# A change to a kernel

A Trainium2 kernel in raw Bass. Each change is traced through the code before it is run; then its result is given, and at the end why.

## The inputs

From the reference program:

~~~python
kernel_name = 'mk_dlrm_tower_d1_rec_r8_8f63c8'
~~~

The reference program's inputs, by name, type and shape:

~~~text
r_dense_features: float32 [2048, 128]
ids: int32 [2048, 26]
tbl_0: float32 [1250, 128]
tbl_1: float32 [1000, 128]
tbl_2: float32 [1250, 128]
tbl_3: float32 [12500, 128]
tbl_4: float32 [1250, 128]
tbl_5: float32 [1000, 128]
tbl_6: float32 [125000, 128]
tbl_7: float32 [1000, 128]
tbl_8: float32 [1250, 128]
tbl_9: float32 [1000, 128]
tbl_10: float32 [12500, 128]
tbl_11: float32 [1250, 128]
tbl_12: float32 [1250, 128]
tbl_13: float32 [1250, 128]
tbl_14: float32 [1250, 128]
tbl_15: float32 [1250, 128]
tbl_16: float32 [1250, 128]
tbl_17: float32 [1000, 128]
tbl_18: float32 [1250, 128]
tbl_19: float32 [1250, 128]
tbl_20: float32 [1000, 128]
tbl_21: float32 [1250, 128]
tbl_22: float32 [1000, 128]
tbl_23: float32 [12500, 128]
tbl_24: float32 [1000, 128]
tbl_25: float32 [1000, 128]
W_top1: float32 [607, 512]
b_top1: float32 [512]
W_top2: float32 [512, 256]
b_top2: float32 [256]
W_top3: float32 [256, 1]
~~~

## The kernel

This version passes the check below. Lines that stand in the diff are not repeated here, as marked.

~~~python
from contextlib import ExitStack
import numpy as np
import concourse.bass as bass
from concourse import mybir
F32, F32R, I32 = mybir.dt.float32, mybir.dt.float32r, mybir.dt.int32
ALU = mybir.AluOpType
P = 128
BATCH, D, FEATURES = 2048, 128, 26
TILES = BATCH // P
PER_BLOCK = 2
BLOCKS = TILES // PER_BLOCK
LAST = BLOCKS - 1
COLS = PER_BLOCK * P
VECTORS = FEATURES + 1
HALF = (VECTORS - 1) // 2
PAIRS = VECTORS * HALF
# ... lines 17 to 22 stand in the diff
N_ROW, N_PRODUCT = len(ROW_FEATURES), len(PRODUCT_FEATURES)
SLOT_VECTORS = [0] + [f + 1 for f in ROW_FEATURES] + [f + 1 for f in PRODUCT_FEATURES]
PRODUCT_SLOT = 1 + N_ROW
TABLE_ROWS = 1000
CHUNKS = -(-TABLE_ROWS // P)
ROWS_K = TABLE_ROWS // CHUNKS
ROWS_SPRAY = ROWS_K - ROWS_K % 16
HOT = 3
HIGH, LOW = range(2)
SPREAD = 2
SPREADS = N_PRODUCT // SPREAD
SPREAD_PLACES = 2
FIRST_IDS = [(0, 1), (1, N_PRODUCT)]
PART_PAIRS = [(HIGH, HIGH), (HIGH, LOW), (LOW, HIGH)]
GROUPS = [list(range(a, min(a + 4, PRODUCT_SLOT))) for a in range(0, PRODUCT_SLOT, 4)]
N_GROUPS = len(GROUPS)
EVEN_GROUPS, ODD_GROUPS = (N_GROUPS + 1) // 2, N_GROUPS // 2
IN_QUAD = 4
QUADS = P // IN_QUAD
PER_BANK = 4
FILLS = QUADS // PER_BANK
DOT_BANKS = 3
SQUARE = IN_QUAD * VECTORS
WRAPPED = VECTORS + HALF
SPRAY = 32
WRAP_SPRAY = 16
MARGIN = SPRAY - VECTORS
F_PER_K = P // HALF
K_PAIRS = F_PER_K * HALF
K_TILES = 1 + PAIRS // K_PAIRS
# ... lines 53 to 59 stand in the diff
    at = {}
    for a in range(VECTORS):
        for b in range(a + 1, VECTORS):
            at[a, b] = D + len(at)
    rows = []
    for f in range(VECTORS):
        for k in range(1, HALF + 1):
            pair = SLOT_VECTORS[f], SLOT_VECTORS[(f + k) % VECTORS]
            rows.append(at[min(pair), max(pair)])
    return rows
def build(nc, dense, ids, ids_by_feature, tables, W1, b1, W2, b2, W3, y):
    with ExitStack() as ctx:
        def sb(name, shape, dt=F32):
            return ctx.enter_context(nc.sbuf_tensor(name, shape, dt))
        def sb_split(name, shape):
            with nc.sbuf_tensor("whole_" + name, shape, F32) as whole:
                pass
            low = sb("low_" + name, shape, F32R)
            return whole, [sb("high_" + name, shape, F32R), low]
        def sem(name):
            return ctx.enter_context(nc.semaphore(name))
        def bank(name):
            return ctx.enter_context(nc.psum_tensor(name, [P, 512], F32))
        all_ids = sb("all_ids", [P, TILES, N_ROW], I32)
        tile_ids = sb("tile_ids", [P, PER_BLOCK, N_ROW], I32)
# ... lines 85 to 92 stand in the diff
        combined = sb("combined", [P, PER_BLOCK, P, VECTORS])
        with nc.sbuf_tensor("high_hidden1", [P, LAYER1, COLS], F32R) as high_hidden1:
            pass
        ahead = sb("ahead", [P, N_PRODUCT, P])
        with nc.sbuf_tensor("first_ids", [P, N_PRODUCT, COLS], I32) as first_ids:
            pass
        dots = sb("dots", [P, SQUARE, PER_BLOCK * QUADS])
        with nc.sbuf_tensor("whole_hidden0", [P, K_TILES, COLS], F32) as whole0:
            pass
        low_hidden0 = sb("low_hidden0", [P, K_TILES, COLS], F32R)
        high_dense = sb("high_dense", [P, COLS], F32R)
        with nc.sbuf_tensor("hidden2", [P, LAYER2, PER_BLOCK, P], F32) as hidden2:
            pass
        high_pairs = sb("high_pairs", [P, HIDDEN_LOADS, COLS], F32R)
        def hidden0(part, rows_k, k):
            if part == LOW:
                return low_hidden0[0:rows_k, k, :]
            return high_dense[:] if k == 0 else high_pairs[0:rows_k, k - 1, :]
        with nc.sbuf_tensor("whole_hidden1", [P, LAYER1, COLS], F32) as whole1:
            pass
        hidden1 = [high_hidden1, sb("low_hidden1", [P, LAYER1, COLS], F32R)]
        whole_w1, w1 = sb_split("w1", [P, K_TILES, H1])
        whole_w2, w2 = sb_split("w2", [P, LAYER1, H2])
        w3 = sb("w3", [P, LAYER2])
        bias1 = sb("bias1", [P, LAYER1])
# ... lines 118 to 133 stand in the diff
        weights_loaded = sem("weights_loaded")
# ... lines 135 to 142 stand in the diff
        hidden1_may_split = sem("hidden1_may_split")
        hidden1_high = sem("hidden1_high")
        hidden1_split = sem("hidden1_split")
        dense_high = sem("dense_high")
        table_loaded = [sem(f"table_loaded{n}") for n in range(N_PRODUCT)]
        high_part_made = sem("high_part_made")
        table_split = sem("table_split")
        identity_cleared = sem("identity_cleared")
        constants_ready = sem("constants_ready")
        tile_may_start = sem("tile_may_start")
        ids_copied = sem("ids_copied")
        tile_ids_ready = sem("tile_ids_ready")
        gathered = [[sem(f"gathered{u}_{g}") for g in range(N_GROUPS)] for u in range(PER_BLOCK)]
        dense_loaded = [sem(f"dense_loaded{u}") for u in range(PER_BLOCK)]
        one_hot_ready = sem("one_hot_ready")
        half_used = sem("half_used")
        product_done = sem("product_done")
        product_copied = sem("product_copied")
        ahead_moved = sem("ahead_moved")
        turned_done = sem("turned_done")
        even_copied = sem("even_copied")
        odd_copied = sem("odd_copied")
        dense_kept = sem("dense_kept")
        dots_done = sem("dots_done")
        dots_copied = sem("dots_copied")
        dots_may_change = sem("dots_may_change")
        scratch_stored = sem("scratch_stored")
        hidden_loaded = [sem(f"hidden_loaded{k}") for k in range(HIDDEN_LOADS)]
        scratch_left = sem("scratch_left")
        layer_done = sem("layer_done")
        layer_copied = sem("layer_copied")
        y_stored = sem("y_stored")
        block = ctx.enter_context(nc.Block())
        TURNS = PER_BLOCK * N_GROUPS
# ... lines 177 to 188 stand in the diff
                sp.dma_start(rows[:, u, 0:1, :],
                             dense_by_tile[:, bass.ds(m * PER_BLOCK + u, 1), :]).then_inc(dense_loaded[u], 16)
            def load_spread_ids(m, q):
                i = q % SPREAD_PLACES
                sp.dma_start(spread_ids[:, i], ids_by_feature[bass.ds(m, 1), q * SPREAD:(q + 1) * SPREAD, :].rearrange(
                    "m f s -> m (f s)").to_broadcast([P, SPREAD * COLS]).rearrange(
                    "p (f s) -> p f s", f=SPREAD)).then_inc(spread_loaded[i], 16)
            def load_first_ids(i):
                a, b = FIRST_IDS[i]
                sp.dma_start(first_ids[:, a:b, :], ids_by_feature[0:1, a:b, :].rearrange(
                    "m f s -> m (f s)").to_broadcast([P, (b - a) * COLS]).rearrange(
                    "p (f s) -> p f s", f=b - a)).then_inc(first_ids_loaded[i], 16)
            def load_table(n):
                t = tables[PRODUCT_FEATURES[n]]
# ... lines 203 to 214 stand in the diff
                    load_spread_ids(m + q // SPREADS, q % SPREADS)
# ... lines 216 to 226 stand in the diff
                    before = MARGIN if j == IN_QUAD - 1 else 0
                    a, r, c = VECTORS * j - before, MARGIN - before, VECTORS * j
                    sp.dma_start(scratch[r:r + SPRAY, 1:VECTORS, j, s],
                                 dots[a:a + SPRAY, c + 1:c + VECTORS, s]).then_inc(scratch_stored, 16)
# ... lines 231 to 250 stand in the diff
            load_first_ids(1)
            for n in range(1, N_PRODUCT):
                load_table(n)
            load_dense(0, 0)
# ... lines 255 to 261 stand in the diff
                sp.dma_start(bias2[:], b2.rearrange("(k p) -> p k", p=P)).then_inc(weights_loaded, 16)
            next_dense(0, 0)
# ... lines 264 to 285 stand in the diff
        def _(pool):
            def gather_tile(m, u, first):
                if not first:
                    pool.wait_ge(turned_done, (m - 1) * TURNS + (u + 1) * N_GROUPS)
                    pool.sem_inc(tile_may_start, 1)
                nc.gpsimd.tensor_copy(tile_ids[:, u, :], all_ids[:, bass.ds(m * PER_BLOCK + u, 1), :].rearrange(
                    "p t f -> p (t f)")).then_inc(ids_copied, 1)
                pool.wait_ge(ids_copied, m * PER_BLOCK + u + 1)
                pool.sem_inc(tile_ids_ready, 1)
                for g, slots in enumerate(GROUPS):
                    for slot in slots:
                        if slot == 0:
                            continue
                        f = ROW_FEATURES[slot - 1]
                        nc.gpsimd.indirect_dma_start(
                            rows[:, u, slot, :], None, tables[f][:, :],
                            bass.IndirectOffsetOnAxis(ap=tile_ids[:, u, slot - 1:slot], axis=0)).then_inc(gathered[u][g], 16)
            nc.gpsimd.memset(identity[:], 0.0).then_inc(identity_cleared, 1)
            nc.gpsimd.iota(chunk_row[:], pattern=[[1, CHUNKS]], base=0, channel_multiplier=CHUNKS,
                           allow_small_or_imprecise_dtypes=True).then_inc(constants_ready, 1)
            pool.wait_ge(identity_cleared, 1)
            nc.gpsimd.affine_select(out=identity[:], in_=identity[:], compare_op=ALU.not_equal, fill=1.0, base=0,
                                    pattern=[[-1, P]], channel_multiplier=1).then_inc(constants_ready, 1)
            pool.wait_ge(ids_loaded, 16)
            for u in range(PER_BLOCK):
                gather_tile(0, u, True)
            with pool.Fori(1, BLOCKS) as m:
                for u in range(PER_BLOCK):
                    gather_tile(m, u, False)
        @block.tensor
        def _(pe):
            def look_up_products(m, first):
                for n in range(N_PRODUCT):
                    pe.wait_ge(one_hot_ready, m * N_PRODUCT + n + 1)
                    if first:
                        pe.wait_ge(table_split, n + 1)
                    if n >= 2:
                        pe.wait_ge(product_copied, m * N_PRODUCT + n - 1)
                    for c in range(CHUNKS):
                        for part in (HIGH, LOW):
                            last = nc.tensor.matmul(looked_up[n % 2][:, 0:COLS], parts[part][0:ROWS_K, n, c, :],
                                                    one_hot[0:ROWS_K, n % HOT, c, :],
                                                    start=(c == 0 and part == HIGH),
                                                    stop=(c == CHUNKS - 1 and part == LOW))
                        if c == CHUNKS // 2 - 1:
                            last.then_inc(half_used, 1)
                    last.then_inc(product_done, 1)
            def turn_tile(m, u, products, first=False):
                if not first:
                    pe.wait_ge(dots_copied, (m * PER_BLOCK + u) * FILLS)
                pe.wait_ge(dense_loaded[u], (m + 1) * 16)
                for g, slots in enumerate(GROUPS):
                    if g == 2:
                        pe.wait_ge(product_copied, products)
                    pe.wait_ge(gathered[u][g], (m + 1) * 16 * (len(slots) - (g == 0)))
                    for q, slot in enumerate(slots):
                        last = nc.tensor.transpose(group_bank[g][:, q * P:(q + 1) * P], rows[:, u, slot, :], identity[:])
                    last.then_inc(turned_done, 1)
            def dot_tile(m, u):
                pe.wait_ge(even_copied, (m * PER_BLOCK + u + 1) * EVEN_GROUPS)
                pe.wait_ge(odd_copied, (m * PER_BLOCK + u + 1) * ODD_GROUPS)
                if u == 0:
                    pe.wait_ge(product_copied, (m + 1) * N_PRODUCT)
                else:
                    pe.wait_ge(ahead_moved, m + 1)
                for b in range(FILLS):
                    if b >= DOT_BANKS:
                        pe.wait_ge(dots_copied, m * DOT_FILLS + u * FILLS + b - DOT_BANKS + 1)
                    for q in range(PER_BANK):
                        at = (b * PER_BANK + q) * IN_QUAD
                        quad = combined[:, u, at:at + IN_QUAD, :].rearrange("d j s -> d (j s)")
                        last = nc.tensor.matmul(dot_bank[b % DOT_BANKS][0:SQUARE, q * SQUARE:(q + 1) * SQUARE], quad, quad,
                                                start=True, stop=True)
# ... lines 359 to 413 stand in the diff
                last.then_inc(layer_done, 1)
            look_up_products(0, True)
            turn_tile(0, 0, N_PRODUCT, True)
            dot_tile(0, 0)
            turn_tile(0, 1, N_PRODUCT)
            dot_tile(0, 1)
            look_up_products(1, False)
            def steady(m, first):
                turn_tile(m, 0, (m + 1) * N_PRODUCT)
                if not first:
                    layer2(m - 2)
                dot_tile(m, 0)
                if not first:
                    layer3(m - 2)
                look_up_products(m + 1, False)
                turn_tile(m, 1, (m + 2) * N_PRODUCT)
                layer1(m - 1, first, outs=FIRST_OUTS)
                dot_tile(m, 1)
                layer1(m - 1, first, outs=LAST_OUTS)
            steady(1, True)
            with pe.Fori(2, LAST) as m:
# ... lines 435 to 452 stand in the diff
            return (combined[:, u, :, slots[0]:slots[0] + n],
                    group_bank[g][:, 0:n * P].rearrange("d (s p) -> d p s", s=n))
        @block.scalar
        def _(act):
            def copy_products(m, features=range(N_PRODUCT)):
                for n in features:
                    act.wait_ge(product_done, m * N_PRODUCT + n + 1)
                    nc.scalar.copy(combined[:, 0, :, PRODUCT_SLOT + n], looked_up[n % 2][:, 0:P])
                    nc.scalar.copy(ahead[:, n, :], looked_up[n % 2][:, P:COLS]).then_inc(product_copied, 1)
            def move_ahead(m, products):
                act.wait_ge(product_copied, products)
                act.sem_inc(dots_may_change, 1)
                nc.scalar.copy(combined[:, 1, :, PRODUCT_SLOT:VECTORS],
                               ahead[:].rearrange("d n p -> d p n")).then_inc(ahead_moved, 1)
            def copy_turned(m, u):
                for g in range(1, N_GROUPS, 2):
                    act.wait_ge(turned_done, m * TURNS + u * N_GROUPS + g + 1)
                    to, of = group_views(u, g)
                    nc.scalar.copy(to, of).then_inc(odd_copied, 1)
            def copy_dots(m, u, first):
                if u == 0 and not first:
                    act.wait_ge(scratch_stored, m * SCRATCH_STORES * 16)
                    act.sem_inc(dots_may_change, 1)
                for b in range(FILLS):
                    act.wait_ge(dots_done, m * DOT_FILLS + u * FILLS + b + 1)
                    at = u * QUADS + b * PER_BANK
# ... lines 479 to 501 stand in the diff
                nc.scalar.copy(parts[HIGH][0:ROWS_K, n, :, :], whole_tables[0:ROWS_K, n, :, :]).then_inc(high_part_made, 1)
            copy_products(0)
            move_ahead(0, N_PRODUCT)
            act.wait_ge(weights_loaded, WEIGHT_LOADS * 16)
            nc.scalar.copy(w2[HIGH][:], whole_w2[:]).then_inc(weights_high, 1)
            copy_turned(0, 0)
            act.wait_ge(one_hot_ready, N_PRODUCT)
            copy_dots(0, 0, True)
            nc.scalar.copy(w1[HIGH][0:K_PAIRS, 1:K_TILES, :], whole_w1[0:K_PAIRS, 1:K_TILES, :]).then_inc(weights_high, 1)
            act.wait_ge(weights_folded, 1)
            nc.scalar.copy(w1[HIGH][:, 0, :], whole_w1[:, 0, :]).then_inc(weights_high, 1)
            copy_turned(0, 1)
            act.wait_ge(even_copied, EVEN_GROUPS + 1)
            high_dense_parts()
            copy_dots(0, 1, True)
            copy_products(1)
            move_ahead(1, 2 * N_PRODUCT)
            def steady(m):
                copy_turned(m, 0)
                copy_dots(m, 0, False)
                copy_products(m + 1, range(SPLIT_AFTER))
                split_pairs(m - 1)
                copy_products(m + 1, range(SPLIT_AFTER, N_PRODUCT))
# ... lines 525 to 539 stand in the diff
                dve.wait_ge(table_loaded[n], 32)
                dve.wait_ge(high_part_made, n + 1)
                nc.vector.tensor_tensor(parts[LOW][0:ROWS_K, n, :, :], whole_tables[0:ROWS_K, n, :, :],
                                        parts[HIGH][0:ROWS_K, n, :, :], ALU.subtract).then_inc(table_split, 1)
            def make_one_hots(m, n, first):
                q = n // SPREAD
                i = q % SPREAD_PLACES
                of = first_ids[:, n, :] if first else spread_ids[:, i, n % SPREAD, :]
                if first and n < len(FIRST_IDS):
                    dve.wait_ge(first_ids_loaded[n], 16)
                elif not first and n % SPREAD == 0:
                    dve.wait_ge(spread_loaded[i], ((m - 1) * (SPREADS // SPREAD_PLACES) + q // SPREAD_PLACES + 1) * 16)
                if n < HOT and not first:
                    dve.wait_ge(product_done, m * N_PRODUCT)
                for c in range(CHUNKS):
                    if n >= HOT and c == 0:
                        dve.wait_ge(half_used, m * N_PRODUCT + n - HOT + 1)
                    if n >= HOT and c == CHUNKS // 2:
                        dve.wait_ge(product_done, m * N_PRODUCT + n - HOT + 1)
                    last = nc.vector.tensor_scalar(one_hot[:, n % HOT, c, :], of,
                                                   chunk_row[:, c:c + 1], None, ALU.is_equal)
                last.then_inc(one_hot_ready, 1)
            def copy_turned(m, u, first=False):
                if u == 0 and not first:
                    dve.wait_ge(dense_kept, m)
                for g in range(0, N_GROUPS, 2):
                    dve.wait_ge(turned_done, m * TURNS + u * N_GROUPS + g + 1)
                    to, of = group_views(u, g)
                    nc.vector.tensor_copy(to, of).then_inc(even_copied, 1)
            def keep_dense(m, first):
# ... lines 570 to 621 stand in the diff
                make_low_part(n)
            copy_turned(0, 0, True)
            for n in range(HOT):
                make_one_hots(1, n, False)
            dve.wait_ge(weights_loaded, WEIGHT_LOADS * 16)
            nc.vector.tensor_tensor(whole_w1[:, 0, :], whole_w1[:, 0, :], w1_again, ALU.add).then_inc(weights_folded, 1)
            copy_turned(0, 1)
            keep_dense(0, True)
            dve.wait_ge(weights_high, WEIGHT_SPLITS)
            nc.vector.tensor_tensor(w2[LOW][:], whole_w2[:], w2[HIGH][:], ALU.subtract).then_inc(weights_split, 1)
            nc.vector.tensor_tensor(w1[LOW][0:K_PAIRS, 1:K_TILES, :], whole_w1[0:K_PAIRS, 1:K_TILES, :],
                                    w1[HIGH][0:K_PAIRS, 1:K_TILES, :], ALU.subtract).then_inc(weights_split, 1)
            nc.vector.tensor_tensor(w1[LOW][:, 0, :], whole_w1[:, 0, :], w1[HIGH][:, 0, :],
                                    ALU.subtract).then_inc(weights_split, 1)
            for n in range(HOT, N_PRODUCT):
                make_one_hots(1, n, False)
            def steady(m, first):
                copy_turned(m, 0)
                if not first:
                    relu_layer2(m - 2)
                for n in range(HOT):
                    make_one_hots(m + 1, n, False)
                if not first:
                    copy_y(m - 2)
                for n in range(HOT, N_PRODUCT):
                    make_one_hots(m + 1, n, False)
                low_pairs(m - 1)
                copy_turned(m, 1)
                relu_layer1(m - 1)
                keep_dense(m, False)
                low_hidden1(m - 1, LAYER1 - 1)
            steady(1, True)
            with dve.Fori(2, LAST) as m:
                steady(m, False)
            copy_turned(LAST, 0)
# ... lines 657 to 674 stand in the diff
    import concourse.bacc as bacc
    from concourse.bass_utils import run_bass_kernel_spmd as run
    nc = bacc.Bacc("TRN2", target_bir_lowering=False, num_devices=1)
    order = list(range(D)) + pair_rows() + list(range(D + PAIRS, D + PAIRS + D))
    arrays, args = {}, {}
    for name in _INS:
        a = np.asarray(inputs[name])
        if name == 'W_top1':
            a = a[np.array(order)]
        if name == 'ids':
            a = a[:, ROW_FEATURES]
        a = np.ascontiguousarray(a)
        arrays["in_" + name] = a
        args[name] = nc.dram_tensor("in_" + name, a.shape, mybir.dt.from_np(a.dtype), kind="ExternalInput").ap()
    a = np.asarray(inputs['ids'])[:, PRODUCT_FEATURES].reshape(P, BLOCKS, PER_BLOCK, N_PRODUCT)
    a = np.ascontiguousarray(a.transpose(1, 3, 2, 0).reshape(BLOCKS, N_PRODUCT, COLS))
    arrays["in_ids_by_feature"] = a
    by_feature = nc.dram_tensor("in_ids_by_feature", a.shape, mybir.dt.from_np(a.dtype), kind="ExternalInput").ap()
    y = nc.dram_tensor("out_y", (BATCH, 1), F32, kind="ExternalOutput").ap()
    build(nc, args['r_dense_features'], args['ids'], by_feature, [args[f'tbl_{i}'] for i in range(FEATURES)],
          args['W_top1'], args['b_top1'], args['W_top2'], args['b_top2'], args['W_top3'], y)
    return run(nc, [arrays], core_ids=[0]).results[0]["out_y"]
~~~

## The check

Each version is built for the chip and then run in the instruction-level simulator with its race detector on. The run must end, and the outputs must be finite and agree with the reference within bounds. A version can fail by a data race, a semaphore race, a deadlock, NaN or inf, wrong values, a read of memory that it has not written, or a refusal by the build. The simulator fills memory that was never written with NaN and refuses most reads of bytes that still belong to an earlier tile.

## Change 1, to the kernel above

~~~diff
--- before.py
+++ after.py
@@ -17,6 +17,7 @@
 H1, H2 = 512, 256
 LAYER1, LAYER2 = H1 // P, H2 // P
 LAYERS = LAYER1 + LAYER2 + 1
+BOTH = list(range(PER_BLOCK))
 FIRST_OUTS, LAST_OUTS = range(1), range(1, LAYER1)
 PRODUCT_FEATURES = [1, 5, 7, 9, 17, 20, 22, 24]
 ROW_FEATURES = [f for f in range(FEATURES) if f not in PRODUCT_FEATURES]
@@ -53,7 +54,6 @@
 SCRATCH_STORES = 2 * IN_QUAD
 HIDDEN_LOADS = K_TILES - 1
 WEIGHT_LOADS = 7
-AGAIN_LOADS = 4
 WEIGHT_SPLITS = 3
 SPLIT_AFTER = 5
 def pair_rows():
@@ -85,8 +85,6 @@
         spread_ids = sb("spread_ids", [P, SPREAD_PLACES, SPREAD, COLS], I32)
         rows = sb("rows", [P, PER_BLOCK, PRODUCT_SLOT, D])
         whole_tables, parts = sb_split("tables", [P, N_PRODUCT, CHUNKS, D])
-        with nc.sbuf_tensor("last_weights", [P, HOT * CHUNKS * COLS], F32) as last_weights:
-            pass
         one_hot = sb("one_hot", [P, HOT, CHUNKS, COLS], F32R)
         chunk_row = sb("chunk_row", [P, CHUNKS])
         identity = sb("identity", [P, P])
@@ -118,16 +116,12 @@
         bias2 = sb("bias2", [P, LAYER2])
         y_sb = sb("y_sb", [P, TILES])
         w1_again = whole1[:].rearrange("p k s -> p (k s)")[:, 0:H1]
-        last_w1 = last_weights[:, 0:K_TILES * H1].rearrange("p (k n) -> p k n", k=K_TILES)
-        last_w1_again = last_weights[:, K_TILES * H1:(K_TILES + 1) * H1]
-        last_w2 = last_weights[:, (K_TILES + 1) * H1:(K_TILES + 1) * H1 + LAYER1 * H2].rearrange("p (k n) -> p k n", k=LAYER1)
         scratch = nc.dram_tensor("scratch", (MARGIN + SPRAY, WRAPPED, IN_QUAD, PER_BLOCK * QUADS), F32).ap()
         turned = [bank(f"turned{i}") for i in range(2)]
         looked_up = [bank(f"looked_up{i}") for i in range(2)]
         dot_bank = [bank("dot_bank0"), bank("dot_bank1"), turned[1]]
         group_bank = [turned[0], turned[1], looked_up[0], looked_up[1], dot_bank[0]]
         mlp_bank = [bank(f"mlp_bank{i}") for i in range(2)]
-        layer1_bank = mlp_bank + looked_up
         ids_loaded = sem("ids_loaded")
         first_ids_loaded = [sem(f"first_ids_loaded{i}") for i in range(len(FIRST_IDS))]
         spread_loaded = [sem(f"spread_loaded{i}") for i in range(SPREAD_PLACES)]
@@ -135,8 +129,6 @@
         weights_folded = sem("weights_folded")
         weights_high = sem("weights_high")
         weights_split = sem("weights_split")
-        last_weights_loaded = sem("last_weights_loaded")
-        last_weights_folded = sem("last_weights_folded")
         pairs_may_split = sem("pairs_may_split")
         pairs_high = sem("pairs_high")
         pairs_split = sem("pairs_split")
@@ -177,12 +169,8 @@
         DOT_FILLS = PER_BLOCK * FILLS
         ids_by_tile = ids.rearrange("(p t) f -> p t f", t=TILES)
         dense_by_tile = dense.rearrange("(p t) d -> p t d", t=TILES)
-        def columns(ap, only):
-            if only is None:
-                return ap
-            return ap.rearrange("k (j u i) -> k u j i", j=IN_QUAD, u=PER_BLOCK)[:, only]
-        def tile_columns(ap, only):
-            return ap[:, 0:COLS] if only is None else ap[:, 0:P]
+        def tile_columns(ap, u):
+            return ap.rearrange("k (j u i) -> k u j i", j=IN_QUAD, u=PER_BLOCK)[:, u]
         @block.sync
         def _(sp):
             def load_dense(m, u):
@@ -203,12 +191,6 @@
                 t = t.rearrange("(p c) d -> p c d", c=CHUNKS)
                 for a, b in ((0, ROWS_SPRAY), (ROWS_SPRAY, ROWS_K)):
                     sp.dma_start(whole_tables[a:b, n, :, :], t[a:b]).then_inc(table_loaded[n], 16)
-            def load_weights(to_w1, to_again, to_w2, loaded):
-                sp.dma_start(to_w1[:, 0, :], W1[0:D, :]).then_inc(loaded, 16)
-                sp.dma_start(to_again, W1[D + PAIRS:D + PAIRS + D, :]).then_inc(loaded, 16)
-                sp.dma_start(to_w1[0:K_PAIRS, 1:K_TILES, :],
-                             W1[D:D + PAIRS, :].rearrange("(k p) n -> p k n", p=K_PAIRS)).then_inc(loaded, 16)
-                sp.dma_start(to_w2, W2.rearrange("(k p) n -> p k n", p=P)).then_inc(loaded, 16)
             def next_spread_ids(m, spreads):
                 for q in spreads:
                     sp.wait_ge(one_hot_ready, m * N_PRODUCT + (q - SPREAD_PLACES + 1) * SPREAD)
@@ -216,11 +198,11 @@
             def next_dense(m, u):
                 sp.wait_ge(turned_done, m * TURNS + (u + 1) * N_GROUPS)
                 load_dense(m + 1, u)
-            def through_scratch(n, fills, first, only):
-                s = slice(0, PER_BLOCK * QUADS) if only is None else slice(only * QUADS, (only + 1) * QUADS)
+            def store_dots(m, tiles, fills, first=False):
+                s = slice(tiles[0] * QUADS, (tiles[-1] + 1) * QUADS)
                 if not first:
                     for k in range(HIDDEN_LOADS):
-                        sp.wait_ge(hidden_loaded[k], n * 16)
+                        sp.wait_ge(hidden_loaded[k], m * 16)
                         sp.sem_inc(scratch_left, 1)
                 sp.wait_ge(dots_copied, fills)
                 for j in range(IN_QUAD):
@@ -231,20 +213,16 @@
                     a, r = VECTORS * (j + 1) - WRAP_SPRAY, MARGIN + VECTORS - WRAP_SPRAY
                     sp.dma_start(scratch[r:r + WRAP_SPRAY, VECTORS:WRAPPED, j, s],
                                  dots[a:a + WRAP_SPRAY, c:c + HALF, s]).then_inc(scratch_stored, 16)
-                sp.wait_ge(scratch_stored, (n + 1) * SCRATCH_STORES * 16)
-                if not first:
-                    sp.wait_ge(layer_done, (n - 1) * LAYERS + LAYER1)
+            def load_pairs(m, stores, first=False):
+                sp.wait_ge(scratch_stored, stores * SCRATCH_STORES * 16)
+                if not first:
+                    sp.wait_ge(layer_done, (m - 1) * LAYERS + LAYER1)
                 for k in range(HIDDEN_LOADS):
                     step = WRAPPED + 1
                     at = MARGIN * WRAPPED + step * F_PER_K * k + 1
-                    own = scratch.rearrange("f g j s -> (f g) j s")[at:at + step * F_PER_K, :, s]
-                    if only is None:
-                        own = own.rearrange("(f k) j s -> f k (j s)", k=step)[:, 0:HALF]
-                        sp.dma_start(whole0[0:K_PAIRS, 1 + k, :], own).then_inc(hidden_loaded[k], 16)
-                    else:
-                        to = whole0[0:K_PAIRS, 1 + k, :].rearrange("p (j u i) -> p j u i", j=IN_QUAD, u=PER_BLOCK)
-                        own = own.rearrange("(f k) j s -> f k j s", k=step)[:, 0:HALF]
-                        sp.dma_start(to[:, :, only, :], own).then_inc(hidden_loaded[k], 16)
+                    own = scratch.rearrange("f g j s -> (f g) j s")[at:at + step * F_PER_K]
+                    own = own.rearrange("(f k) j s -> f k (j s)", k=step)[:, 0:HALF]
+                    sp.dma_start(whole0[0:K_PAIRS, 1 + k, :], own).then_inc(hidden_loaded[k], 16)
             sp.dma_start(all_ids[:], ids_by_tile).then_inc(ids_loaded, 16)
             load_first_ids(0)
             load_table(0)
@@ -255,7 +233,11 @@
             for q in range(SPREAD_PLACES):
                 load_spread_ids(1, q)
             load_dense(0, 1)
-            load_weights(whole_w1, w1_again, whole_w2[:], weights_loaded)
+            sp.dma_start(whole_w1[:, 0, :], W1[0:D, :]).then_inc(weights_loaded, 16)
+            sp.dma_start(w1_again, W1[D + PAIRS:D + PAIRS + D, :]).then_inc(weights_loaded, 16)
+            sp.dma_start(whole_w1[0:K_PAIRS, 1:K_TILES, :],
+                         W1[D:D + PAIRS, :].rearrange("(k p) n -> p k n", p=K_PAIRS)).then_inc(weights_loaded, 16)
+            sp.dma_start(whole_w2[:], W2.rearrange("(k p) n -> p k n", p=P)).then_inc(weights_loaded, 16)
             with nc.allow_non_contiguous_dma(reason="a few hundred words of biases, once"):
                 sp.dma_start(w3[:], W3.rearrange("(k p) o -> p (k o)", p=P)).then_inc(weights_loaded, 16)
                 sp.dma_start(bias1[:], b1.rearrange("(k p) -> p k", p=P)).then_inc(weights_loaded, 16)
@@ -264,22 +246,24 @@
             next_spread_ids(1, range(SPREAD_PLACES, SPREADS + SPREAD_PLACES - 3))
             next_dense(0, 1)
             next_spread_ids(1, range(SPREADS + SPREAD_PLACES - 3, SPREADS))
-            through_scratch(0, DOT_FILLS, True, None)
+            store_dots(0, BOTH, DOT_FILLS, True)
+            load_pairs(0, 1, True)
             next_spread_ids(1, range(SPREADS, SPREADS + SPREAD_PLACES))
             with sp.Fori(1, BLOCKS - 2) as m:
                 next_dense(m, 0)
                 next_spread_ids(m + 1, range(SPREAD_PLACES, SPREADS + SPREAD_PLACES))
                 next_dense(m, 1)
-                through_scratch(m, (m + 1) * DOT_FILLS, False, None)
+                store_dots(m, BOTH, (m + 1) * DOT_FILLS)
+                load_pairs(m, m + 1)
             next_dense(LAST - 1, 0)
             next_spread_ids(LAST, range(SPREAD_PLACES, SPREADS))
-            sp.wait_ge(product_done, BLOCKS * N_PRODUCT)
-            load_weights(last_w1, last_w1_again, last_w2, last_weights_loaded)
             next_dense(LAST - 1, 1)
-            through_scratch(LAST - 1, LAST * DOT_FILLS, False, None)
-            through_scratch(LAST, LAST * DOT_FILLS + FILLS, False, 0)
-            through_scratch(LAST + 1, BLOCKS * DOT_FILLS, False, 1)
-            sp.wait_ge(layer_copied, (BLOCKS + 1) * LAYERS)
+            store_dots(LAST - 1, BOTH, LAST * DOT_FILLS)
+            load_pairs(LAST - 1, LAST)
+            store_dots(LAST, [0], LAST * DOT_FILLS + FILLS)
+            store_dots(LAST, [1], BLOCKS * DOT_FILLS)
+            load_pairs(LAST, BLOCKS + 1)
+            sp.wait_ge(layer_copied, BLOCKS * LAYERS)
             sp.dma_start(y.rearrange("(p t) o -> p (t o)", t=TILES), y_sb[:]).then_inc(y_stored, 16)
             sp.wait_ge(y_stored, 16)
         @block.gpsimd
@@ -359,55 +343,34 @@
                     last.then_inc(dots_done, 1)
             def layer1(n, first, outs=range(LAYER1)):
                 pe.wait_ge(dense_kept, n + 1)
-                pe.wait_ge(pairs_split, n + 1)
                 if first:
                     pe.wait_ge(weights_split, WEIGHT_SPLITS)
                 for o in outs:
                     if not first or o >= 2:
                         pe.wait_ge(layer_copied, n * LAYERS + max(0, o - 1))
                     for k in range(K_TILES):
+                        if k > 0 and o == 0:
+                            pe.wait_ge(pairs_split, n * HIDDEN_LOADS + k)
                         rows_k = P if k == 0 else K_PAIRS
                         for w, x in PART_PAIRS:
                             last = nc.tensor.matmul(mlp_bank[o % 2][:, 0:COLS], w1[w][0:rows_k, k, o * P:(o + 1) * P],
                                                     hidden0(x, rows_k, k), start=(k == 0 and w == x),
                                                     stop=(k == K_TILES - 1 and w == LOW))
                     last.then_inc(layer_done, 1)
-            def layer1_of_tile(n, only):
-                pe.wait_ge(last_weights_loaded, AGAIN_LOADS * 16)
-                pe.wait_ge(last_weights_folded, 1)
-                pe.wait_ge(dense_kept, BLOCKS)
-                pe.wait_ge(layer_copied, n * LAYERS)
-                for k in range(K_TILES):
-                    if k > 0:
-                        pe.wait_ge(hidden_loaded[k - 1], (n + 1) * 16)
-                    rows_k = P if k == 0 else K_PAIRS
-                    for o in range(LAYER1):
-                        last = nc.tensor.matmul(layer1_bank[o][:, 0:P].rearrange("h (j i) -> h j i", j=IN_QUAD),
-                                                last_w1[0:rows_k, k, o * P:(o + 1) * P],
-                                                columns(whole0[0:rows_k, k, :], only),
-                                                start=(k == 0), stop=(k == K_TILES - 1))
-                        if k == K_TILES - 1:
-                            last.then_inc(layer_done, 1)
             def layer2(n):
-                pe.wait_ge(hidden1_split, (n + 1) * LAYER1)
+                pe.wait_ge(layer_copied, n * LAYERS + LAYER1 - 1)
                 for o in range(LAYER2):
                     for k in range(LAYER1):
+                        if o == 0:
+                            pe.wait_ge(hidden1_split, n * LAYER1 + k + 1)
                         for w, x in PART_PAIRS:
                             last = nc.tensor.matmul(mlp_bank[o % 2][:, 0:COLS], w2[w][:, k, o * P:(o + 1) * P],
                                                     hidden1[x][:, k, :], start=(k == 0 and w == x),
                                                     stop=(k == LAYER1 - 1 and w == LOW))
                     last.then_inc(layer_done, 1)
-            def layer2_of_tile(n):
-                for o in range(LAYER2):
-                    for k in range(LAYER1):
-                        if o == 0:
-                            pe.wait_ge(layer_copied, n * LAYERS + k + 1)
-                        last = nc.tensor.matmul(mlp_bank[o % 2][:, 0:P], last_w2[:, k, o * P:(o + 1) * P],
-                                                whole1[:, k, 0:P], start=(k == 0), stop=(k == LAYER1 - 1))
-                    last.then_inc(layer_done, 1)
-            def layer3(n, only=None):
+            def layer3(n):
                 pe.wait_ge(layer_copied, n * LAYERS + LAYER1 + LAYER2)
-                for u in (range(PER_BLOCK) if only is None else [only]):
+                for u in range(PER_BLOCK):
                     for k in range(LAYER2):
                         last = nc.tensor.matmul(mlp_bank[0][:, u:u + 1], hidden2[:, k, u, :], w3[:, k:k + 1],
                                                 start=(k == 0), stop=(k == LAYER2 - 1))
@@ -435,18 +398,17 @@
                 steady(m, False)
             turn_tile(LAST, 0, BLOCKS * N_PRODUCT)
             layer2(LAST - 2)
+            dot_tile(LAST, 0)
             layer3(LAST - 2)
-            dot_tile(LAST, 0)
             turn_tile(LAST, 1, BLOCKS * N_PRODUCT)
             layer1(LAST - 1, False, outs=FIRST_OUTS)
             dot_tile(LAST, 1)
             layer1(LAST - 1, False, outs=LAST_OUTS)
             layer2(LAST - 1)
             layer3(LAST - 1)
-            for u in range(PER_BLOCK):
-                layer1_of_tile(LAST + u, u)
-                layer2_of_tile(LAST + u)
-                layer3(LAST + u, u)
+            layer1(LAST, False)
+            layer2(LAST)
+            layer3(LAST)
         def group_views(u, g):
             slots = GROUPS[g]
             n = len(slots)
@@ -479,23 +441,31 @@
                     nc.scalar.copy(dots[0:SQUARE, :, at:at + PER_BANK],
                                    dot_bank[b % DOT_BANKS][0:SQUARE, 0:PER_BANK * SQUARE].rearrange(
                                        "p (q c) -> p c q", q=PER_BANK)).then_inc(dots_copied, 1)
-            def split_pairs(n):
+            def split_pairs(n, one_by_one=False):
                 for k in range(HIDDEN_LOADS):
                     act.wait_ge(hidden_loaded[k], (n + 1) * 16)
-                    act.sem_inc(pairs_may_split, 1)
-                nc.scalar.copy(high_pairs[0:K_PAIRS], whole0[0:K_PAIRS, 1:K_TILES, :]).then_inc(pairs_high, 1)
-            def split_hidden1(m, moved, dense):
+                    if one_by_one:
+                        high_pair_rows(k, k + 1)
+                    else:
+                        act.sem_inc(pairs_may_split, 1)
+                if not one_by_one:
+                    high_pair_rows(0, HIDDEN_LOADS)
+            def high_pair_rows(a, b):
+                nc.scalar.copy(high_pairs[0:K_PAIRS, a:b], whole0[0:K_PAIRS, 1 + a:1 + b, :]).then_inc(pairs_high, b - a)
+            def split_hidden1(m, moved):
                 act.wait_ge(ahead_moved, moved)
                 act.sem_inc(hidden1_may_split, 1)
                 for o in range(LAYER1):
-                    if o == LAYER1 - 1 and dense:
+                    if o == LAYER1 - 1:
                         act.wait_ge(layer_done, (m - 1) * LAYERS + LAYER1)
                         high_dense_parts()
-                    act.wait_ge(layer_copied, (m - 1) * LAYERS + o + 1)
-                    nc.scalar.copy(hidden1[HIGH][:, o, :], whole1[:, o, :]).then_inc(hidden1_high, 1)
+                    high_output(m - 1, o)
+            def high_output(n, o):
+                act.wait_ge(layer_copied, n * LAYERS + o + 1)
+                nc.scalar.copy(hidden1[HIGH][:, o, :], whole1[:, o, :]).then_inc(hidden1_high, 1)
             def high_dense_parts():
                 for u in range(PER_BLOCK):
-                    nc.scalar.copy(columns(high_dense[:], u), combined[:, u, :, 0].rearrange(
+                    nc.scalar.copy(tile_columns(high_dense[:], u), combined[:, u, :, 0].rearrange(
                         "d (i j) -> d j i", j=IN_QUAD)).then_inc(dense_high, 1)
             for n in range(N_PRODUCT):
                 act.wait_ge(table_loaded[n], 32)
@@ -525,15 +495,20 @@
                 copy_turned(m, 1)
                 copy_dots(m, 1, False)
                 move_ahead(m + 1, (m + 2) * N_PRODUCT)
-                split_hidden1(m, m + 2, True)
+                split_hidden1(m, m + 2)
             with act.Fori(1, LAST) as m:
                 steady(m)
             copy_turned(LAST, 0)
             copy_dots(LAST, 0, False)
+            act.wait_ge(layer_done, (LAST - 1) * LAYERS)
             split_pairs(LAST - 1)
             copy_turned(LAST, 1)
             copy_dots(LAST, 1, False)
-            split_hidden1(LAST, BLOCKS, False)
+            split_hidden1(LAST, BLOCKS)
+            act.wait_ge(layer_done, LAST * LAYERS)
+            split_pairs(LAST, True)
+            for o in range(LAYER1):
+                high_output(LAST, o)
         @block.vector
         def _(dve):
             def make_low_part(n):
@@ -570,52 +545,38 @@
                 dve.wait_ge(even_copied, (m * PER_BLOCK + 1) * EVEN_GROUPS + 1)
                 if not first:
                     dve.wait_ge(layer_done, (m - 1) * LAYERS + LAYER1)
-                if m is LAST:
-                    for u in range(PER_BLOCK):
-                        last = nc.vector.tensor_copy(columns(whole0[:, 0, :], u),
-                                                     combined[:, u, :, 0].rearrange("d (i j) -> d j i", j=IN_QUAD))
-                    last.then_inc(dense_kept, 1)
-                    return
                 dve.wait_ge(dense_high, (m + 1) * PER_BLOCK)
                 for u in range(PER_BLOCK):
-                    last = nc.vector.tensor_tensor(columns(low_hidden0[:, 0, :], u),
+                    last = nc.vector.tensor_tensor(tile_columns(low_hidden0[:, 0, :], u),
                                                    combined[:, u, :, 0].rearrange("d (i j) -> d j i", j=IN_QUAD),
-                                                   columns(high_dense[:], u), ALU.subtract)
+                                                   tile_columns(high_dense[:], u), ALU.subtract)
                 last.then_inc(dense_kept, 1)
-            def low_pairs(n):
-                dve.wait_ge(pairs_high, n + 1)
-                nc.vector.tensor_tensor(low_hidden0[0:K_PAIRS, 1:K_TILES, :], whole0[0:K_PAIRS, 1:K_TILES, :],
-                                        high_pairs[0:K_PAIRS], ALU.subtract).then_inc(pairs_split, 1)
+            def low_pairs(n, one_by_one=False):
+                for a, b in ([(k, k + 1) for k in range(HIDDEN_LOADS)] if one_by_one else [(0, HIDDEN_LOADS)]):
+                    dve.wait_ge(pairs_high, n * HIDDEN_LOADS + b)
+                    nc.vector.tensor_tensor(low_hidden0[0:K_PAIRS, 1 + a:1 + b, :], whole0[0:K_PAIRS, 1 + a:1 + b, :],
+                                            high_pairs[0:K_PAIRS, a:b], ALU.subtract).then_inc(pairs_split, b - a)
             def low_hidden1(n, o):
                 dve.wait_ge(hidden1_high, n * LAYER1 + o + 1)
                 nc.vector.tensor_tensor(hidden1[LOW][:, o, :], whole1[:, o, :], hidden1[HIGH][:, o, :],
                                         ALU.subtract).then_inc(hidden1_split, 1)
-            def relu_layer1(n, only=None):
+            def relu_layer1(n):
                 for o in range(LAYER1):
                     dve.wait_ge(layer_done, n * LAYERS + o + 1)
-                    of = mlp_bank[o % 2] if only is None else layer1_bank[o]
-                    nc.vector.tensor_scalar(tile_columns(whole1[:, o, :], only), tile_columns(of, only),
+                    nc.vector.tensor_scalar(whole1[:, o, :], mlp_bank[o % 2][:, 0:COLS],
                                             bias1[:, o:o + 1], 0.0, ALU.add, ALU.max).then_inc(layer_copied, 1)
-                    if only is None and o > 0:
+                    if o > 0:
                         low_hidden1(n, o - 1)
-            def relu_layer2(n, only=None):
+            def relu_layer2(n):
                 for o in range(LAYER2):
                     dve.wait_ge(layer_done, n * LAYERS + LAYER1 + o + 1)
-                    of = tile_columns(mlp_bank[o % 2], only)
-                    to = hidden2[:, o, :, :].rearrange("h u (i j) -> h j u i", j=IN_QUAD)
-                    if only is None:
-                        of = of.rearrange("h (j u i) -> h j u i", j=IN_QUAD, u=PER_BLOCK)
-                    else:
-                        of, to = of.rearrange("h (j i) -> h j i", j=IN_QUAD), to[:, :, only, :]
-                    nc.vector.tensor_scalar(to, of, bias2[:, o:o + 1], 0.0, ALU.add, ALU.max).then_inc(layer_copied, 1)
-            def copy_y(n, only=None):
+                    nc.vector.tensor_scalar(hidden2[:, o, :, :].rearrange("h u (i j) -> h j u i", j=IN_QUAD),
+                                            mlp_bank[o % 2][:, 0:COLS].rearrange("h (j u i) -> h j u i", j=IN_QUAD, u=PER_BLOCK),
+                                            bias2[:, o:o + 1], 0.0, ALU.add, ALU.max).then_inc(layer_copied, 1)
+            def copy_y(n):
                 dve.wait_ge(layer_done, (n + 1) * LAYERS)
-                if only is None:
-                    to, of = y_sb[:, bass.ds(n * PER_BLOCK, PER_BLOCK)], mlp_bank[0][:, 0:PER_BLOCK]
-                else:
-                    t = LAST * PER_BLOCK + only
-                    to, of = y_sb[:, t:t + 1], mlp_bank[0][:, only:only + 1]
-                nc.vector.tensor_copy(to, of).then_inc(layer_copied, 1)
+                nc.vector.tensor_copy(y_sb[:, bass.ds(n * PER_BLOCK, PER_BLOCK)],
+                                      mlp_bank[0][:, 0:PER_BLOCK]).then_inc(layer_copied, 1)
             dve.wait_ge(constants_ready, 2)
             for n in range(N_PRODUCT):
                 make_one_hots(0, n, True)
@@ -657,18 +618,17 @@
             relu_layer2(LAST - 2)
             copy_y(LAST - 2)
             low_pairs(LAST - 1)
-            dve.wait_ge(last_weights_loaded, AGAIN_LOADS * 16)
-            nc.vector.tensor_tensor(last_w1[:, 0, :], last_w1[:, 0, :], last_w1_again, ALU.add).then_inc(last_weights_folded, 1)
             copy_turned(LAST, 1)
             relu_layer1(LAST - 1)
             low_hidden1(LAST - 1, LAYER1 - 1)
             keep_dense(LAST, False)
             relu_layer2(LAST - 1)
             copy_y(LAST - 1)
-            for u in range(PER_BLOCK):
-                relu_layer1(LAST + u, u)
-                relu_layer2(LAST + u, u)
-                copy_y(LAST + u, u)
+            low_pairs(LAST, True)
+            relu_layer1(LAST)
+            low_hidden1(LAST, LAYER1 - 1)
+            relu_layer2(LAST)
+            copy_y(LAST)
 _INS = (['r_dense_features', 'ids'] + [f'tbl_{i}' for i in range(FEATURES)]
         + ['W_top1', 'b_top1', 'W_top2', 'b_top2', 'W_top3'])
 def kernel(**inputs):
~~~

### Trace

1. The diff, in order.
- Constants: `BOTH` is added and `AGAIN_LOADS` removed.
- Buffers: the `last_weights` alias over `one_hot` goes, with its views, `layer1_bank` and two semaphores.
- `columns` becomes a two-argument `tile_columns`.
- SP: `load_weights` is written inline. `through_scratch` splits into `store_dots` and `load_pairs`. The tail stores tiles 0 and 1 of LAST separately and loads pairs once; the final wait is `BLOCKS * LAYERS`.
- PE: `pairs_split` is waited per k and `hidden1_split` per k. The per-tile functions go. In the tail `layer3(LAST - 2)` moves behind `dot_tile(LAST, 0)`, and LAST uses the ordinary layers.
- ACT: `high_pair_rows` and `high_output`, two new `layer_done` waits, and a split of block LAST.
- DVE: `low_pairs` gains one-by-one form, the per-tile branches go, and the tail uses the ordinary functions.

2. Constants: VECTORS 27, HALF 13, PAIRS 351, F_PER_K 9, K_PAIRS 117, K_TILES 4, HIDDEN_LOADS 3, LAYER1 4, LAYER2 2, LAYERS 7, BLOCKS 8, LAST 7, FILLS 8, DOT_FILLS 16, SCRATCH_STORES 8.

3. Aliases. A tensor opened in `with ...: pass` gives its bytes to the next one: `high_hidden1` lies under `ahead` (4 KiB each), `whole0` under `low_hidden0`, `hidden2` (2 KiB) under `high_pairs` (3 KiB), and `whole1` under `low_hidden1`. These pairs carry the hazards below. Removing `last_weights` leaves `one_hot` sole owner of its bytes, and no remaining line names the removed views.

4. `pairs_high` and `pairs_split` now count by 3 per block through `then_inc(..., b - a)`. ACT blocks 0..5 in the loop give 18, `split_pairs(LAST - 1)` gives 21, then three single steps give 24. DVE waits `n * 3 + b`: 3 for n=0, 21 for n=6, and 22, 23, 24 for n=7. PE waits `n * 3 + k` for k=1..3, all reached. Is an increment of 3 by a compute instruction legal? The Trainium skill's overview page gives compute increments as 1, without showing a build check. This stays a small open risk.

5. SP counts. `store_dots(m)` waits `hidden_loaded[k] >= m * 16`. For m=7 both calls wait for 112; loads 0..6 give 7 × 16 = 112, so both pass without a load between them. Stores total 9 calls × 8 × 16 = 1152, and `load_pairs(LAST, BLOCKS + 1)` waits 9 × 8 × 16 = 1152. Since only the full sum is awaited, sharing the semaphore among those stores is safe. The two calls write disjoint `s` columns 0:32 and 32:64, and read disjoint columns of `dots`, so `copy_dots(LAST, 1)` does not touch what the first call reads. ACT's wait before rewriting `dots` is 7 × 128, after which only later fills allow more stores.

6. Does `load_pairs(LAST)` overwrite live `low_hidden0`? It waits `layer_done >= 6 * 7 + 4 = 46`, all four outputs of `layer1(6)`. PE finishes matmuls in program order, and those reads followed `low_pairs(6)`. Closed. Rows and slices (0:117, k 1..3) are what `split_pairs` reads.

7. `layer3(LAST - 2)` now comes after `dot_tile(LAST, 0)`, so finished dots no longer prove that `hidden2` was read. Can `split_pairs(LAST - 1)` overwrite `hidden2`? The new `act.wait_ge(layer_done, (LAST - 1) * LAYERS)` is 42, the end of `layer3(5)`. That line closes it. For block 7, the wait on 49 is the end of `layer3(6)`, before `split_pairs(LAST, True)`. Conversely `relu_layer2(7)` waits `layer_done >= 54`, past all four outputs of `layer1(7)`, before writing over `high_pairs`. In the loop, `product_done` of five look-ups for m+1 places `split_pairs(m-1)` behind `layer3(m-2)`.

8. Does the wait for 42 make a cycle? ACT has already issued `copy_dots(LAST, 0)`, so `dot_tile(LAST, 0)` ends. `layer3(5)` needs `layer_copied` 41 from `relu_layer2(5)`, which DVE runs before `low_pairs(6)`. `layer2(5)` needs `hidden1_split` 24; block 5 was split in the loop's m=6. No cycle. DVE then waits `pairs_high` 21, ACT gives it, and `layer1(6)` starts after `turn_tile(LAST, 1)`. DVE reaches `copy_turned(LAST, 1)` after `low_pairs(6)`, and ACT after `split_pairs`. Loading pairs 6 needs fills 112 and `layer_done` 39, both earlier.

9. `split_hidden1(LAST, BLOCKS)`: `ahead_moved` gets 2 from blocks 0 and 1 plus 6 from the loop, equal to 8. At o=3 ACT waits 46 and writes `high_dense`. `layer1(6)` needs `layer_copied` up to 44 for o=3; DVE reaches it through `low_hidden1(6, 0)`, fed by ACT's o=0 copy. `dense_high` reaches 8 × 2 = 16, as `keep_dense(LAST)` asks. ACT's read of `combined[:, 1, :, 0]` follows `dot_tile(LAST, 1)`, which waited for the even copies, since 46 includes outputs after it. DVE does `low_hidden1(6, 3)` before `keep_dense`; its ACT copy follows the dense copies. No cycle.

10. Block 7 on PE. `dense_kept` is 8: blocks 0, 1..6 and LAST. o=0 and o=1 wait `layer_copied` 49, o=2 50, o=3 51, freeing each `mlp_bank` in turn. `layer2(7)` waits 52, so bank 0 is free from o=2. Its o=1 uses bank 1 and has no own wait, but o=0 passed k=3 with `hidden1_split` 32, which follows `relu` of o=3. The same line covers bank 1 in every trip. Waits inside an accumulation group interleave no other matmul into that bank.

11. Hidden1 for block 7: `high_output(7, o)` writes `high_hidden1` after `layer_done` 49, so `layer2(6)` has read it. `relu_layer1(7)` writes `whole1` over `low_hidden1` after 50, also behind `layer2(6)`. `hidden1_high` totals 28 + 4 = 32. Each low part waits for its own count.

12. One-by-one `low_pairs(7)`: slice k is subtracted in place only after ACT's copy of slice k; ACT's next copy touches another slice. DVE reaches this after `copy_y(6)`, whose 49 ACT also needs; no mutual wait.

13. End: eight blocks × 7 = 56 `layer_copied`, matching SP's final wait. `copy_y(7)` fills columns 14:16. The new views are the old rearranges; the last block uses the split float32r path of other blocks, so accuracy should match them. SBUF does not grow.

14. Every count agrees and each alias has an ordering line. The riskiest access is `split_pairs` over `hidden2` in the tail, closed by the wait on `(LAST - 1) * LAYERS`. The open doubt is the increment of 3. The forecast is a pass.

Verdict before the run: it passes the check (chance of passing: 88 in 100).

### Result

The version passed the check.

## Why change 1 passed

A near version failed with a data race:

~~~text
PsumBankConflict: PSUM bank conflict (core 0): PE WRITE(mlp_bank0) and the earlier DVE READ(mlp_bank0) both use PSUM bank 6, partitions 0-31, and nothing orders them: the earlier instruction is DVE instruction #223 and engine PE is only synchronized with DVE instructions through #222.
[cut]
~~~

From that version to this one:

~~~diff
--- before.py
+++ after.py
@@ -359,4 +359,5 @@
                     last.then_inc(layer_done, 1)
             def layer2(n):
+                pe.wait_ge(layer_copied, n * LAYERS + LAYER1 - 1)
                 for o in range(LAYER2):
                     for k in range(LAYER1):
~~~

The place most easily broken is the first matmul of `layer2`, which writes `mlp_bank[0]`. Before the change PE waited once for `hidden1_split, (n + 1) * LAYER1`, which follows every relu of layer 1. The change waits per k, so k=0 needs only n * 4 + 1. DVE issues relu o=0, relu o=1, `low_hidden1(n, 0)`, relu o=2: that first count proves relu o=1 done, but not relu o=2, which also reads `mlp_bank[0]`. Nor does `layer1` help: its o=3 waits for `layer_copied` n * 7 + 2, again relu o=1.

The line `pe.wait_ge(layer_copied, n * LAYERS + LAYER1 - 1)` asks for n * 7 + 3, which is relu o=2. Bank 1 is covered because o=1 comes after the k=3 wait, n * 4 + 4, behind relu o=3.

The near version lacks only this line, and its message fits: PE is ordered with DVE through #222, likely `low_hidden1(n, 0)`, while #223, likely relu o=2, still reads `mlp_bank0`. The message does not give the block. The Trainium skill's PSUM page states the rule: a TensorE write and a VectorE read of one bank and quadrant must not overlap; the chip raises an error rather than stalling. The needed counts come from the code.

The trace in hindsight. Step 10 decided it: "`layer2(7)` waits 52, so bank 0 is free from o=2", and k=3's `hidden1_split` 32 covers bank 1. Both recount correctly.

Step 9 is false where it says of `layer_copied` 44 "DVE reaches it through `low_hidden1(6, 0)`". The value 44 is relu o=1, issued before `low_hidden1(6, 0)`, so no ACT copy of hidden1 stands in its way. That order is why the first split count leaves relu o=2 unproved.

Step 14 names the `hidden2` alias as riskiest; the near run instead shows the bank wait to be load-bearing. The doubt in step 4 about an increment of 3 is settled for the build and simulator only.

To carry over. When one wait for a whole layer is split into a wait per k, check whether the old full count also freed the output bank, and find the consumer's last read of that bank in its engine's issue order.
